# Interleaving the feed-forward stage with the attention stage inside a pipelined step: order of work on PE, ACT and DVE

A Trainium2 kernel in raw Bass, reviewed for correctness before it was run.

## The reference

~~~python
import numpy as np
import jax
import jax.numpy as jnp
def _softmax(x, axis=-1):
    return jax.nn.softmax(x, axis=axis)
def _gelu(x):
    return jax.nn.gelu(x, approximate=True)
def _silu(x):
    return jax.nn.silu(x)
def _sigmoid(x):
    return jax.nn.sigmoid(x)
def _layernorm(x, axis=-1, eps=1e-05):
    m = jnp.mean(x, axis=axis, keepdims=True)
    v = jnp.var(x, axis=axis, keepdims=True)
    return (x - m) / jnp.sqrt(v + eps)
def _scatter_add(tgt, idx, src, axis=0):
    return tgt.at[idx].add(src)
def _segment_sum(src, seg, n):
    return jax.ops.segment_sum(src, seg, n)
kernel_name = 'mk_xattn_ffn_d1_seqx_r4_ab06d1'
def setup_inputs(seed: int=0):
    np.random.seed(seed)
    _w = jnp.asarray
    def _rec_inputs():
        import jax
        import jax.numpy as jnp
        _rk = jax.random.key(seed)
        x = -0.0002928 + 1 * jax.random.normal(jax.random.fold_in(_rk, 1), (4, 1024, 256), jnp.float32)
        _lenS = 1024 - jax.random.randint(jax.random.fold_in(_rk, 7), (4,), 0, max(1, 1024 // 4) + 1, jnp.int32)
        _lenS2 = 64 - jax.random.randint(jax.random.fold_in(_rk, 8), (4,), 0, max(1, 64 // 4) + 1, jnp.int32)
        _ctx_1024P = jax.random.normal(jax.random.fold_in(_rk, 11), (4, 16, 256), jnp.float32)
        _ctx_1024c = jax.random.dirichlet(jax.random.fold_in(_rk, 511), 0.3 * jnp.ones((16,), jnp.float32), (4, 64))
        _ctx_1024t = jnp.einsum('bsk,bkd->bsd', _ctx_1024c, _ctx_1024P)
        _ctx_1024t = _ctx_1024t * jax.lax.rsqrt(jnp.mean(jnp.square(_ctx_1024t)) + 1e-12) * 0.953939
        ctx_1024 = -1.39393e-06 + 0.999914 * (_ctx_1024t + 0.3 * jax.random.normal(jax.random.fold_in(_rk, 611), (4, 64, 256), jnp.float32))
        _validS = jnp.arange(1024)[None, :] < _lenS[:, None]
        _validS2 = jnp.arange(64)[None, :] < _lenS2[:, None]
        _causal = jnp.tril(jnp.ones((1024, 1024), dtype=bool))
        mask_Bx1xSxS2_ik1 = jnp.where(jnp.broadcast_to(_validS2[:, None, None, :], (4, 1, 1024, 64)), 1, 0).astype(jnp.int32)
        return (x, ctx_1024, mask_Bx1xSxS2_ik1)
    x, ctx_1024, mask_Bx1xSxS2_ik1 = _rec_inputs()
    def _L0_xattn_setup():
        import jax, jax.numpy as jnp
        import numpy as np
        D_MODEL = 256
        H = 16
        D_K = D_MODEL // H
        B, S = (2, 512)
        key = jax.random.key(seed)
        ks = jax.random.split(key, 12)
        sd = 1.0 / np.sqrt(D_MODEL)
        return {'query': jax.random.normal(ks[0], (B, S, D_MODEL), dtype=jnp.float32), 'key': jax.random.normal(ks[1], (B, S, D_MODEL), dtype=jnp.float32), 'value': jax.random.normal(ks[2], (B, S, D_MODEL), dtype=jnp.float32), 'mask': jax.random.randint(ks[3], (B, 1, S, S), 0, 2, dtype=jnp.int32), 'Wq': jax.random.normal(ks[4], (D_MODEL, D_MODEL), dtype=jnp.float32) * sd, 'bq': jnp.zeros((D_MODEL,), dtype=jnp.float32), 'Wk': jax.random.normal(ks[5], (D_MODEL, D_K), dtype=jnp.float32) * sd, 'bk': jnp.zeros((D_K,), dtype=jnp.float32), 'Wv': jax.random.normal(ks[6], (D_MODEL, D_K), dtype=jnp.float32) * sd, 'bv': jnp.zeros((D_K,), dtype=jnp.float32), 'Wo': jax.random.normal(ks[7], (D_MODEL, D_MODEL), dtype=jnp.float32) * sd, 'bo': jnp.zeros((D_MODEL,), dtype=jnp.float32)}
    _L0_xattn_all = _L0_xattn_setup()
    _L0_xattn_in = {k: v for k, v in _L0_xattn_all.items() if k in ('Wq', 'bq', 'Wk', 'bk', 'Wv', 'bv', 'Wo', 'bo')}
    del _L0_xattn_all
    def _L0_ffn_setup():
        import jax, jax.numpy as jnp
        import numpy as np
        B, S, D = (4, 512, 256)
        P = 9
        DM = D // 4
        EPS = 1e-05
        def _mix(x, mix_kernel):
            xp = jnp.pad(x, ((0, 0), (1, 1), (0, 0)))
            return mix_kernel[0] * xp[:, :-2] + mix_kernel[1] * xp[:, 1:-1] + mix_kernel[2] * xp[:, 2:]
        def _layernorm(h, gamma, beta):
            mu = jnp.mean(h, axis=-1, keepdims=True)
            var = jnp.var(h, axis=-1, keepdims=True)
            return (h - mu) * jax.lax.rsqrt(var + EPS) * gamma + beta
        key = jax.random.key(seed)
        ks = jax.random.split(key, 12)
        sc_in = 1.0 / np.sqrt(D)
        sc_mid = 1.0 / np.sqrt(DM)
        return {'x': jax.random.normal(ks[0], (B, S, D), dtype=jnp.float32), 'mix_kernel': jax.random.normal(ks[1], (3, D), dtype=jnp.float32) * 0.5, 'W1': jax.random.normal(ks[2], (P, D, DM), dtype=jnp.float32) * sc_in, 'b1': jnp.zeros((P, DM), dtype=jnp.float32), 'W2': jax.random.normal(ks[3], (P, DM, D), dtype=jnp.float32) * sc_mid, 'b2': jnp.zeros((P, D), dtype=jnp.float32), 'Wo1': jax.random.normal(ks[4], (D, DM), dtype=jnp.float32) * sc_in, 'bo1': jnp.zeros((DM,), dtype=jnp.float32), 'Wo2': jax.random.normal(ks[5], (DM, P), dtype=jnp.float32) * sc_mid, 'bo2': jnp.zeros((P,), dtype=jnp.float32), 'gamma': jnp.ones((D,), dtype=jnp.float32), 'beta': jnp.zeros((D,), dtype=jnp.float32)}
    _L0_ffn_all = _L0_ffn_setup()
    _L0_ffn_in = {k: v for k, v in _L0_ffn_all.items() if k in ('mix_kernel', 'W1', 'b1', 'W2', 'b2', 'Wo1', 'bo1', 'Wo2', 'bo2', 'gamma', 'beta')}
    del _L0_ffn_all
    return {'x': x, 'ctx_1024': ctx_1024, 'mask_Bx1xSxS2_ik1': mask_Bx1xSxS2_ik1, 'L0_xattn_Wq': _L0_xattn_in['Wq'], 'L0_xattn_bq': _L0_xattn_in['bq'], 'L0_xattn_Wk': _L0_xattn_in['Wk'], 'L0_xattn_bk': _L0_xattn_in['bk'], 'L0_xattn_Wv': _L0_xattn_in['Wv'], 'L0_xattn_bv': _L0_xattn_in['bv'], 'L0_xattn_Wo': _L0_xattn_in['Wo'], 'L0_xattn_bo': _L0_xattn_in['bo'], 'L0_ffn_mix_kernel': _L0_ffn_in['mix_kernel'], 'L0_ffn_W1': _L0_ffn_in['W1'], 'L0_ffn_b1': _L0_ffn_in['b1'], 'L0_ffn_W2': _L0_ffn_in['W2'], 'L0_ffn_b2': _L0_ffn_in['b2'], 'L0_ffn_Wo1': _L0_ffn_in['Wo1'], 'L0_ffn_bo1': _L0_ffn_in['bo1'], 'L0_ffn_Wo2': _L0_ffn_in['Wo2'], 'L0_ffn_bo2': _L0_ffn_in['bo2'], 'L0_ffn_gamma': _L0_ffn_in['gamma'], 'L0_ffn_beta': _L0_ffn_in['beta']}
def reference(x, ctx_1024, mask_Bx1xSxS2_ik1, L0_xattn_Wq, L0_xattn_bq, L0_xattn_Wk, L0_xattn_bk, L0_xattn_Wv, L0_xattn_bv, L0_xattn_Wo, L0_xattn_bo, L0_ffn_mix_kernel, L0_ffn_W1, L0_ffn_b1, L0_ffn_W2, L0_ffn_b2, L0_ffn_Wo1, L0_ffn_bo1, L0_ffn_Wo2, L0_ffn_bo2, L0_ffn_gamma, L0_ffn_beta):
    import jax
    import jax.numpy as jnp
    def _L0_xattn_ref(query, key, value, mask, Wq, bq, Wk, bk, Wv, bv, Wo, bo):
        import jax, jax.numpy as jnp
        import numpy as np
        D_MODEL = 256
        H = 16
        D_K = D_MODEL // H
        B, S = (2, 512)
        b, s, _ = query.shape
        q = query @ Wq + bq
        k = key @ Wk + bk
        v = value @ Wv + bv
        q = q.reshape(b, s, H, D_K).transpose(0, 2, 1, 3)
        scores = jnp.einsum('bhqd,bkd->bhqk', q, k) / jnp.sqrt(jnp.float32(D_K))
        scores = jnp.where(mask == 0, jnp.float32(-1000000000.0), scores)
        attn = jax.nn.softmax(scores, axis=-1)
        x = jnp.einsum('bhqk,bkd->bhqd', attn, v)
        x = x.transpose(0, 2, 1, 3).reshape(b, s, H * D_K)
        return x @ Wo + bo
    def _L0_ffn_ref(x, mix_kernel, W1, b1, W2, b2, Wo1, bo1, Wo2, bo2, gamma, beta):
        import jax, jax.numpy as jnp
        import numpy as np
        B, S, D = (4, 512, 256)
        P = 9
        DM = D // 4
        EPS = 1e-05
        def _mix(x, mix_kernel):
            xp = jnp.pad(x, ((0, 0), (1, 1), (0, 0)))
            return mix_kernel[0] * xp[:, :-2] + mix_kernel[1] * xp[:, 1:-1] + mix_kernel[2] * xp[:, 2:]
        def _layernorm(h, gamma, beta):
            mu = jnp.mean(h, axis=-1, keepdims=True)
            var = jnp.var(h, axis=-1, keepdims=True)
            return (h - mu) * jax.lax.rsqrt(var + EPS) * gamma + beta
        x_mixed = _mix(x, mix_kernel)
        h = jnp.einsum('bsd,pdm->bspm', x_mixed, W1) + b1
        stacked_paths = jnp.einsum('bspm,pmd->bspd', h, W2) + b2
        scores = jnp.tanh(x_mixed @ Wo1 + bo1) @ Wo2 + bo2
        idx = jnp.argmax(scores, axis=-1)
        weights = jax.nn.one_hot(idx, P, dtype=stacked_paths.dtype)
        collapsed = jnp.einsum('bspd,bsp->bsd', stacked_paths, weights)
        return _layernorm(x + collapsed, gamma, beta)
    x = x + _L0_xattn_ref(_layernorm(x, axis=-1), ctx_1024, ctx_1024, mask_Bx1xSxS2_ik1, L0_xattn_Wq, L0_xattn_bq, L0_xattn_Wk, L0_xattn_bk, L0_xattn_Wv, L0_xattn_bv, L0_xattn_Wo, L0_xattn_bo)
    x = x + _L0_ffn_ref(_layernorm(x, axis=-1), L0_ffn_mix_kernel, L0_ffn_W1, L0_ffn_b1, L0_ffn_W2, L0_ffn_b2, L0_ffn_Wo1, L0_ffn_bo1, L0_ffn_Wo2, L0_ffn_bo2, L0_ffn_gamma, L0_ffn_beta)
    return x
_drawn_inputs = setup_inputs
def setup_inputs(seed=0):
    import zlib
    import numpy as np
    out = dict(_drawn_inputs(seed))
    spreads = {'L0_xattn_bq': (0.0, 0.1),
     'L0_xattn_bk': (0.0, 0.1),
     'L0_xattn_bv': (0.0, 0.1),
     'L0_xattn_bo': (0.0, 0.1),
     'L0_ffn_b1': (0.0, 0.1),
     'L0_ffn_b2': (0.0, 0.1),
     'L0_ffn_bo1': (0.0, 0.1),
     'L0_ffn_bo2': (0.0, 0.1),
     'L0_ffn_gamma': (1.0, 0.2),
     'L0_ffn_beta': (0.0, 0.1)}
    factors = {}
    for name, (base, spread) in spreads.items():
        noise = np.random.default_rng([zlib.crc32(name.encode()), seed]).standard_normal(out[name].shape)
        drawn = base * np.exp(spread * noise) if base else spread * noise
        out[name] = jnp.asarray(drawn.astype(out[name].dtype))
    for name, factor in factors.items():
        out[name] = (out[name] * factor).astype(out[name].dtype)
    return out
~~~

## The kernel before

This version passed the check below.

Parts that the change does not touch are left out, as marked.

~~~python
from contextlib import ExitStack
import numpy as np
import concourse.bass as bass
from concourse import mybir
F32 = mybir.dt.float32
F32R = mybir.dt.float32r
BF16 = mybir.dt.bfloat16
I32 = mybir.dt.int32
ALU = mybir.AluOpType
ACT = mybir.ActivationFunctionType
AX = mybir.AxisListType
P = 128
B, S, D = 4, 1024, 256
SK = 64
H, DK = 16, 16
NPATH, DM = 9, 64
CH = 512
NJ = S // CH
NT = CH // P
KD = D // P
NPAIR = H // 2
NM = 5
EPS = 1e-5
MASKED = -float(2.0 ** 100)
C_ID = 0
C_IB = C_ID + P
C_D4 = C_IB + P // 2
C_D2 = C_D4 + 4 * SK
C_MI = C_D2 + 2 * SK
C_SM = C_MI + CH // 2
C_E = C_SM + 2 * P // 2
C_BC = C_E + NPAIR * 32
C_VM = C_BC + KD * NT * P
C_IO = C_VM + 32
C_R = C_IO + NPATH + 1
C_N = C_R + NM * P // 2
# ... lines 37 to 64 left out
def layer_program(nc, x, ctx, mask, Wq, bq, Wk, bk, Wv, bv, Wo, bo, mixk, W1, b1, W2, b2,
                  Wo1, bo1, Wo2, bo2, gamma, beta, consts, out):
    with ExitStack() as stack:
        def sb(name, shape, dt=F32):
            return stack.enter_context(nc.sbuf_tensor(name, shape, dt))
        def sem(name):
            return stack.enter_context(nc.semaphore(name))
# ... lines 72 to 142 left out
        ps = stack.enter_context(nc.psum_tensor("ps", [P, 8, CH], F32))
# ... lines 144 to 173 left out
        s_st, s_e = sem("scoresT_in_psum"), sem("exp_done")
        s_o, s_dn, s_osb = sem("pv_in_psum"), sem("denominators_in_psum"), sem("pv_copied")
        s_rd, s_bc, s_oT = sem("denominators_inverted"), sem("inverse_spread"), sem("attn_normalised")
        s_wo, s_x1 = sem("wo_in_psum"), sem("x1_done")
# ... lines 178 to 180 left out
        s_mix1, s_mix2, s_xm = sem("mix_one_term"), sem("mix_two_terms"), sem("mixed")
        s_xmh, s_xml = sem("mixed_hi"), sem("mixed_lo")
        s_f, s_fa, s_fv = sem("ffn_slot_filled"), sem("ffn_slot_read_by_act"), sem("ffn_slot_read_by_dve")
        s_gmax, s_gcand, s_gidx, s_oh = sem("gate_max"), sem("gate_cand"), sem("gate_index"), sem("onehot")
# ... lines 185 to 203 left out
        NFA, NFV, NU = NM + 1, NM + 3, 2 * NM + 4
# ... lines 205 to 315 left out
        def _(pe):
# ... lines 317 to 421 left out
            def pv(b, j, front, f):
# ... lines 423 to 434 left out
                for p in range(NPAIR):
                    for k in range(NT):
                        mm = nc.tensor.matmul(ps[32 * k:32 * k + 32, 2, 0:P], cst[:, C_E + 32 * p:C_E + 32 * p + 32],
                                              e[:, p, k * P:(k + 1) * P], start=(p == 0), stop=(p == NPAIR - 1))
                mm.then_inc(s_dn, 1)
            def spread(b, j):
                pe.wait_ge(s_rd, at(b, NJ, j + 1))
# ... lines 442 to 464 left out
            def take_slot(b, j, use, L):
                if L is last:
                    if use == "h4":
                        pe.wait_ge(s_x2T, at(b, NJ * KD, NJ * KD))
                        pe.wait_ge(s_oT, at(b, NJ, NJ))
                    elif use[:3] == "rep":
                        pe.wait_ge(L.s_fa, min(int(use[3]) + 2, NM))
                    elif use == "w2a":
                        pe.wait_ge(L.s_fv, 1)
                    elif use == "w2b":
                        pe.wait_ge(L.s_fv, 2)
                else:
                    before = j * NU + L.uses.index(use) - 2
                    if before < 0:
                        pe.wait_ge(L.s_fv, L.read_by_dve(b, 0, 0))
                    else:
                        act = L.by_act[before % NU]
                        reads = sum(L.by_act[i % NU] == act for i in range(before + 1))
                        if act:
                            pe.wait_ge(L.s_fa, at(b, NJ * NFA, reads))
                        else:
                            pe.wait_ge(L.s_fv, L.first + at(b, NJ * NFV, reads))
                return ps[:, L.bank(j, use), :]
            def w1(b, j, m, L=usual):
                o = take_slot(b, j, f"h{m}", L)
                js, ms = slice(j * CH, (j + 1) * CH), slice(m * P, (m + 1) * P)
                pe.wait_ge(s_xmh, at(b, NJ * KD, (j + 1) * KD))
                two_pass(o, (lambda k: w1h[:, k, ms], lambda k: w1l[:, k, ms]), lambda k: xmh[:, k, js])
                pe.wait_ge(s_xml, at(b, NJ * KD, (j + 1) * KD))
                third_pass(o, lambda k: w1h[:, k, ms], lambda k: xml[:, k, js]).then_inc(L.s_f, 1)
            def gate(b, j, L=usual):
                o = take_slot(b, j, "gate", L)
                pe.wait_ge(L.s_fa, L.read_by_act(b, j, L.tanh))
                for k in range(NT):
                    mm = nc.tensor.matmul(o[:, k * NPATH:(k + 1) * NPATH], thT[DM:, k * P:(k + 1) * P],
                                          wo2[DM:, :], start=True, stop=True)
                mm.then_inc(L.s_f, 1)
            def onehot_transposed(b, j, L=usual):
                o = take_slot(b, j, "ohT", L)[0:NPATH + 1, 0:CH // 2].bitcast(BF16)
                pe.wait_ge(s_oh, at(b, NJ, j + 1))
                for k in range(NT):
                    mm = nc.tensor.transpose(o[:, k * P:(k + 1) * P], oh[:, k, :], ident_b[:, :])
                mm.then_inc(L.s_f, 1)
            def rep(b, j, m, L=usual):
                o = take_slot(b, j, f"rep{m}", L)
                if m == 0:
                    pe.wait_ge(L.s_fa, L.read_by_act(b, j, NFA))
                r = rows_of(m)
                nc.tensor.matmul(o[0:r, :], path_rows[0:NPATH + 1, m * P:m * P + r], ohT[0:NPATH + 1, :],
                                 start=True, stop=True).then_inc(L.s_f, 1)
            def w2_product(b, j, k, terms, L=usual):
                if k % 2 == 0 and terms == "hi":
                    take_slot(b, j, ("w2a", "w2b")[k // 2], L)
                o = ps[:, L.bank(j, ("w2a", "w2b")[k // 2]), (k % 2) * D:(k % 2 + 1) * D]
                ks = slice(k * P, (k + 1) * P)
                for m in range(NM):
                    r = rows_of(m)
                    if terms == "hi":
                        if k == 0:
                            pe.wait_ge(L.s_hh, L.count(b, j, NM, m + 1))
                        nc.tensor.matmul(o, L.hi(m, r)[:, ks], w2h[0:r, m, :], start=(m == 0), stop=False)
                        nc.tensor.matmul(o, L.hi(m, r)[:, ks], w2l[0:r, m, :], start=False, stop=False)
                    else:
                        if k == 0:
                            pe.wait_ge(L.s_hl, L.first + L.count(b, j, NM, m + 1))
                        mm = nc.tensor.matmul(o, L.lo(m, r)[:, ks], w2h[0:r, m, :], start=False, stop=(m == NM - 1))
                if k % 2 == 1 and terms == "lo":
                    mm.then_inc(L.s_f, 1)
            def w2_tiles(b, j, tiles, L=usual):
                for k in tiles:
                    w2_product(b, j, k, "hi", L)
                    w2_product(b, j, k, "lo", L)
            def step(n, front, f, after):
                banks = banks_for_max(n, f)
                fb = 0 if f else 6
                if n:
                    scores_transposed(*n, 0, front)
                if front:
                    wq(*front, fb)
                if n:
                    scores_transposed(*n, 1, front)
                if f:
                    w1(*f, 0)
                    w1(*f, 4)
                    w1(*f, 1)
                    gate(*f)
                if n:
                    pv(*n, front, f)
                if f:
                    w1(*f, 2)
                    w1(*f, 3)
                    onehot_transposed(*f)
                elif front:
                    scores_for_max(*front, 0, banks)
                    scores_for_max(*front, 1, banks)
                if n:
                    spread(*n)
                if f:
                    rep(*f, 0)
                    rep(*f, 1)
                    if front:
                        scores_for_max(*front, 0, banks)
                    rep(*f, 2)
                    if front:
                        scores_for_max(*front, 1, banks)
                elif front:
                    scores_for_max(*front, 2, banks)
                    scores_for_max(*front, 3, banks)
                if n:
                    project_out(*n, (0, 1))
                if f:
                    rep(*f, 3)
                    if front:
                        scores_for_max(*front, 2, banks)
                    rep(*f, 4)
                if n:
                    project_out(*n, (2, 3))
                if f and front:
                    scores_for_max(*front, 3, banks)
                if f:
                    w2_tiles(*f, (0, 1))
                if front:
                    negmax_transposed(*front, fb if n else 0, n)
                if f:
                    w2_tiles(*f, (2, 3))
                if after and not f:
                    t1(*after, 6)
                if n:
                    t2(*n, front)
                if after and f:
                    t1(*after, 0)
            context_transposed()
            keys()
            t1(0, 0, 6)
            values()
            pe.wait_ge(s_wqh, 1)
            pe.wait_ge(s_wql, 1)
            pe.wait_ge(s_rows, 16)
            step(None, (0, 0), None, (0, 1))
            pe.wait_ge(s_cst, 16)
            pe.wait_ge(s_wo_in, 32)
            step((0, 0), (0, 1), None, (1, 0))
            step((0, 1), (1, 0), None, (1, 1))
            for done in (s_w1h, s_w1l, s_w2h, s_w2l):
                pe.wait_ge(done, 1)
            with pe.Fori(1, B - 1) as r:
                step((r, 0), (r, 1), (r - 1, 0), (r + 1, 0))
                step((r, 1), (r + 1, 0), (r - 1, 1), (r + 1, 1))
            step((B - 1, 0), (B - 1, 1), (B - 2, 0), None)
            step((B - 1, 1), None, (B - 2, 1), None)
            f0, f1 = (B - 1, 0), (B - 1, 1)
            w1(*f0, 0)
            w1(*f0, 4)
            w1(*f0, 1)
            gate(*f0)
            w1(*f0, 2)
            w1(*f0, 3)
            onehot_transposed(*f0)
            w1(*f1, 4, last)
            rep(*f0, 0)
            rep(*f0, 1)
            rep(*f0, 2)
            w1(*f1, 0, last)
            rep(*f0, 3)
            w1(*f1, 1, last)
            rep(*f0, 4)
            gate(*f1, last)
            w1(*f1, 2, last)
            w1(*f1, 3, last)
            onehot_transposed(*f1, last)
            for m in range(NM):
                rep(*f1, m, last)
            w2_tiles(*f0, range(NT))
            w2_tiles(*f1, range(NT), last)
        @block.scalar
        def _(act):
            def load(dst, src, s):
                act.dma_start(dst, src).then_inc(s, 16)
            load(ctx_in, ctx.rearrange("b s d -> s b d"), s_ctx)
            load(wk[:, :, :], Wk.rearrange("(c p) n -> p c n", p=P), s_wk)
            load(wv[:, :, :], Wv.rearrange("(c p) n -> p c n", p=P), s_wk)
            load(bks[:, :], bk.rearrange("(h p o) -> h p o", h=1, o=1).broadcast_to([P // DK, DK, 1]), s_wk)
            load(bvs[:, :], row_broadcast(bv, DK), s_wk)
            load(wq32, Wq.rearrange("(c p) n -> p c n", p=P), s_wq)
            load(bqs[:, :], bq.rearrange("(c p) -> p c", p=P), s_wq)
            def wq_high():
                act.wait_ge(s_wq, 32)
                nc.scalar.activation(wqh[:, :, :], wq32, ACT.Copy).then_inc(s_wqh, 1)
            def split_ffn_weights():
                act.wait_ge(s_wf, 16 * WF_LOADS)
                nc.scalar.activation(w1h[:, :, :], w1_32, ACT.Copy).then_inc(s_w1h, 1)
                nc.scalar.activation(w2h[:, 0:4, :], w2_32[:, 0:4, :], ACT.Copy)
                r = DM + NPATH
                nc.scalar.activation(w2h[0:r, 4, :], w2_32[0:r, 4, :], ACT.Copy).then_inc(s_w2h, 1)
            def copies_t1(b, j, bank, first=False):
                act.wait_ge(s_mTp, at(b, NJ, j + 1))
                if not first:
                    act.wait_ge(s_st, at(b, NJ * NPAIR, (j - 1) * NPAIR))
                nc.scalar.activation(mT[:, j, :], bf16_bank(2), ACT.Copy).then_inc(s_mT, 1)
                act.wait_ge(s_qp, at(b, NJ * KD, j * KD))
                for c in range(KD):
                    act.wait_ge(s_xTp, at(b, NJ * KD, j * KD + c + 1))
                    nc.scalar.activation(xTh[:, c, :], ps[:, bank + c, :], ACT.Copy).then_inc(s_xTh, 1)
            def q_copy(b, j, bank):
                act.wait_ge(s_st, at(b, NJ * NPAIR, j * NPAIR))
                for m in range(KD):
                    act.wait_ge(s_qp, at(b, NJ * KD, j * KD + m + 1))
                    nc.scalar.activation(q[:, m, :], ps[:, bank + m, :], ACT.Identity, bias=bqs[:, m:m + 1]).then_inc(s_q, 1)
            def maxima(b, j, bank):
                act.wait_ge(s_nTp, at(b, NJ, j + 1))
                act.wait_ge(s_st, at(b, NJ * NPAIR, j * NPAIR))
                nc.scalar.activation(nmT[:, :], bf16_bank(bank), ACT.Copy).then_inc(s_nT, 1)
            def softmax_exp(b, j):
                act.wait_ge(s_dn, at(b, NJ, j))
                for i in range(4):
                    act.wait_ge(s_st, at(b, NJ * NPAIR, j * NPAIR + 2 * i + 2))
                    bank = 2 + 2 * (i % 2)
                    nc.scalar.activation(e[:, 2 * i:2 * i + 2, :], ps[:, bank:bank + 2, :], ACT.Exp).then_inc(s_e, 1)
            def pv_copy(b, j):
                act.wait_ge(s_o, at(b, NJ, j + 1))
                act.wait_ge(s_wo, at(b, 2 * NJ, 2 * j))
                nc.scalar.activation(osb[:, :, :], ps[:, 0:2, :], ACT.Copy).then_inc(s_osb, 1)
            def copy_t2(b, j):
                act.wait_ge(s_xm, at(b, NJ * KD, 0))
                for c in range(KD):
                    act.wait_ge(s_x2p, at(b, NJ * KD, j * KD + c + 1))
                    nc.scalar.activation(x2T[:, c, 1 + j * CH:1 + (j + 1) * CH], ps[:, c, :], ACT.Copy).then_inc(s_x2T, 1)
            def layernorm1_apply(b, j):
                act.wait_ge(s_xTp, at(b, NJ * KD, j * KD))
                act.wait_ge(s_ln1b, at(b, NJ, j + 1))
                for k in range(NT):
                    a = nc.scalar.activation(xh1[:, k, :], xin[:, j, k, :], ACT.Identity,
                                             bias=ln1[5][:, k:k + 1], scale=ln1[7][:, k:k + 1])
                a.then_inc(s_ln1, 1)
            def mixed_hi(b, j):
                for c in range(KD):
                    act.wait_ge(s_xm, at(b, NJ * KD, j * KD + c + 1))
                    nc.scalar.activation(xmh[:, c, j * CH:(j + 1) * CH], xm[:, c, :], ACT.Copy).then_inc(s_xmh, 1)
            def early_mixed_hi(b):
                for c in range(KD):
                    act.wait_ge(s_early, at(b, KD, c + 1))
                    nc.scalar.activation(xmh[:, c, 0:CH - 1], xm[:, c, 0:CH - 1], ACT.Copy).then_inc(s_earlyh, 1)
            def hidden(b, j, m, L=usual):
                act.wait_ge(L.s_f, L.filled(b, j, f"h{m}"))
                bank = L.bank(j, f"h{m}")
                if L is usual and m == 0:
                    act.wait_ge(s_hl, 1 + at(b, NJ * NM, j * NM))
                if m == 4:
                    if L is last:
                        act.wait_ge(s_dn, at(b, NJ, NJ))
                        act.wait_ge(s_f, usual.filled(b, 0, "gate"))
                    nc.scalar.activation(L.h(4, slice(0, DM)), ps[0:DM, bank, :], ACT.Identity, bias=b1s[0:DM, 4:5])
                    nc.scalar.activation(thT[DM:, :], ps[DM:, bank, :], ACT.Tanh, bias=b1s[DM:, 4:5]).then_inc(L.s_fa, 1)
                else:
                    nc.scalar.activation(L.h(m), ps[:, bank, :], ACT.Identity, bias=b1s[:, m:m + 1]).then_inc(L.s_fa, 1)
            def keep_xh2(b, j):
                act.wait_ge(s_yg, 1 + at(b, NJ, j))
                nc.scalar.activation(xh2f[:, :, :], xh2[:, j], ACT.Copy).then_inc(s_xh2f, 1)
            def onehot_copy(b, j, L=usual):
                act.wait_ge(L.s_f, L.filled(b, j, "ohT"))
                nc.scalar.activation(ohT[0:NPATH + 1, :], ps[0:NPATH + 1, L.bank(j, "ohT"), 0:CH // 2].bitcast(BF16),
                                     ACT.Copy).then_inc(L.s_fa, 1)
            def selected_hi(b, j, m, L=usual):
                act.wait_ge(L.s_fv, L.read_by_dve(b, j, m + 2))
                r = rows_of(m)
                nc.scalar.activation(L.hi(m, r), L.selected(m, r), ACT.Copy).then_inc(L.s_hh, 1)
            def step(n, front, f, after):
                if n:
                    softmax_exp(*n)
                if front:
                    q_copy(*front, 0 if f else 6)
                if f:
                    hidden(*f, 0)
                    hidden(*f, 4)
                if f:
                    hidden(*f, 1)
                if n:
                    pv_copy(*n)
                if f:
                    hidden(*f, 2)
                    hidden(*f, 3)
                    onehot_copy(*f)
                if f and f[1] == 0:
                    mixed_hi(f[0], 1)
                if f and n[1] == NJ - 1:
                    early_mixed_hi(n[0])
                if f:
                    keep_xh2(*f)
                if f:
                    for m in range(NM):
                        selected_hi(*f, m)
                if after:
                    layernorm1_apply(*after)
                if n and n[1] == 0 and not f:
                    split_ffn_weights()
                if front:
                    maxima(*front, 0 if f or not n else 6)
                if after and not f:
                    copies_t1(*after, 6)
                if n:
                    copy_t2(*n)
                if n and n[1] == NJ - 1 and not f:
                    early_mixed_hi(n[0])
                if after and f:
                    copies_t1(*after, 0)
            act.wait_ge(s_init, 1)
            nc.scalar.activation(tables[:, :], halfneg[:, :], ACT.Exp)
            wq_high()
            layernorm1_apply(0, 0)
            copies_t1(0, 0, 6, True)
            step(None, (0, 0), None, (0, 1))
            step((0, 0), (0, 1), None, (1, 0))
            step((0, 1), (1, 0), None, (1, 1))
            act.wait_ge(s_w1l, 1)
            act.wait_ge(s_w2l, 1)
            act.wait_ge(s_ones, 1)
            with act.Fori(1, B - 1) as r:
                step((r, 0), (r, 1), (r - 1, 0), (r + 1, 0))
                step((r, 1), (r + 1, 0), (r - 1, 1), (r + 1, 1))
            step((B - 1, 0), (B - 1, 1), (B - 2, 0), None)
            step((B - 1, 1), None, (B - 2, 1), None)
            f0, f1 = (B - 1, 0), (B - 1, 1)
            hidden(*f0, 0)
            hidden(*f0, 4)
            hidden(*f0, 1)
            mixed_hi(*f1)
            hidden(*f0, 2)
            hidden(*f0, 3)
            onehot_copy(*f0)
            keep_xh2(*f0)
            hidden(*f1, 4, last)
            selected_hi(*f0, 0)
            selected_hi(*f0, 1)
            hidden(*f1, 0, last)
            selected_hi(*f0, 2)
            hidden(*f1, 1, last)
            selected_hi(*f0, 3)
            selected_hi(*f0, 4)
            hidden(*f1, 2, last)
            hidden(*f1, 3, last)
            onehot_copy(*f1, last)
            for m in range(NM):
                selected_hi(*f1, m, last)
        @block.vector
        def _(dve):
            v = nc.vector
            def memsets():
                v.memset(x2T[:, :, 0:1], 0.0).then_inc(s_fv, 1)
                v.memset(x2T[:, :, S + 1:S + 2], 0.0)
                v.memset(oh[:, :, :], 0.0)
            def transposed_context_copied():
                dve.wait_ge(s_setup_pe, 1)
                for a in range(2):
                    ins = v.tensor_copy(ctxT[:, :, :, a, :], ps[:, 3, :].rearrange("p (c b s) -> p c b s", c=KD, b=B))
                ins.then_inc(s_setup_v, 1)
            def key_weights_repeated():
                dve.wait_ge(s_wk, 16 * WK_LOADS)
                v.tensor_copy(wk8[:, :, :].rearrange("p c (h d) -> p c h d", h=8),
                              wk[:, :, :].rearrange("p c (h d) -> p c h d", h=1).broadcast_to([P, KD, 8, DK])).then_inc(s_setup_v, 1)
            def keys():
                dve.wait_ge(s_setup_pe, 2)
                v.tensor_scalar(krep[:, :, :], ps[:, 4, 0:B * SK].rearrange("p (b s) -> p b s", b=B), bks[:, 0:1],
# ... lines 827 to 880 left out
            def normalise(dst, src, ln, s_r, s_done, count):
# ... lines 882 to 884 left out
                a.then_inc(s_done, 1)
            def layernorm1_stats(b, j):
                c = at(b, NJ, j + 1)
                dve.wait_ge(s_x[j], at(b, 16, 16))
# ... lines 889 to 893 left out
            def x_lo(b, j, bank):
# ... lines 895 to 898 left out
                a.then_inc(s_xTl, 1)
            def q_round(b, j):
                for m in range(KD):
                    dve.wait_ge(s_q, at(b, NJ * KD, j * KD + m + 1))
# ... lines 903 to 916 left out
            def invert(b, j):
                dve.wait_ge(s_dn, at(b, NJ, j + 1))
                v.reciprocal(rD[:, :], ps[:, 2, 0:P]).then_inc(s_rd, 1)
            def attn_normalise(b, j):
# ... lines 921 to 953 left out
                    dve.wait_ge(sems[1], n)
                    v.scalar_tensor_tensor(out=xm[:, c, m], in0=x2T[:, c, t + 2:t + 2 + last], scalar=mks[:, 2, c:c + 1],
                                           in1=xm[:, c, m], op0=ALU.mult, op1=ALU.add).then_inc(sems[2], 1)
            def second_mix(b):
                mix(b, 1, CH, (s_mix1, s_mix2, s_xm))
            def early_mix(b):
                mix(b, 0, CH - 1, (s_early1, s_early2, s_early))
            def last_column(b):
                col = slice(CH - 1, CH)
                dve.wait_ge(s_x2T, at(b, NJ * KD, NJ * KD))
                v.tensor_tensor(edge[:, :, :], x2T[:, :, CH - 1:CH + 2], mks[:, :, :].rearrange("p t c -> p c t"),
                                ALU.mult).then_inc(s_edge, 1)
                dve.wait_ge(s_edge, b + 1)
                v.tensor_reduce(xm[:, :, col], edge[:, :, :], AX.X, ALU.add).then_inc(s_xm, KD)
                dve.wait_ge(s_xm, at(b, NJ * KD, KD))
                v.tensor_copy(xmh[:, :, col], xm[:, :, col]).then_inc(s_xmh, KD)
                dve.wait_ge(s_xmh, at(b, NJ * KD, KD))
                dve.wait_ge(s_earlyl, at(b, KD, KD))
                v.tensor_tensor(xml[:, :, col], xm[:, :, col], xmh[:, :, col].bitcast(F32), ALU.subtract).then_inc(s_xml, KD)
            def mixed_lo(b, j):
                for c in range(KD):
                    dve.wait_ge(s_xmh, at(b, NJ * KD, j * KD + c + 1))
                    js = slice(j * CH, (j + 1) * CH)
                    v.tensor_tensor(xml[:, c, js], xm[:, c, :], xmh[:, c, js].bitcast(F32), ALU.subtract).then_inc(s_xml, 1)
            def argmax(b, j, L=usual):
                bank = L.bank(j, "gate")
                c = at(b, NJ, j + 1)
                dve.wait_ge(L.s_f, L.filled(b, j, "gate"))
                v.tensor_tensor(gs[:, :, :], ps[:, bank, 0:NT * NPATH].rearrange("p (k n) -> p k n", n=NPATH),
                                bo2s[:, :].rearrange("p (k n) -> p k n", k=1).broadcast_to([P, NT, NPATH]),
                                ALU.add).then_inc(L.s_fv, 1)
                dve.wait_ge(L.s_fv, L.read_by_dve(b, j, 1))
                v.tensor_reduce(gmax[:, :], gs[:, :, :], AX.X, ALU.max).then_inc(s_gmax, 1)
                dve.wait_ge(s_gmax, c)
                iota = cst[:, C_IO:C_IO + NPATH].rearrange("p (k n) -> p k n", k=1).broadcast_to([P, NT, NPATH])
                def per_tile(t):
                    return t[:, :].rearrange("p (k n) -> p k n", n=1).broadcast_to([P, NT, NPATH])
                v.tensor_tensor(cand[:, :, :], gs[:, :, :], per_tile(gmax), ALU.is_ge).then_inc(s_gcand, 1)
                dve.wait_ge(s_gcand, at(b, 2 * NJ, 2 * j + 1))
                v.tensor_tensor(gs[:, :, :], cand[:, :, :], iota, ALU.mult).then_inc(s_gcand, 1)
                dve.wait_ge(s_gcand, at(b, 2 * NJ, 2 * j + 2))
                v.tensor_reduce(gidx[:, :], gs[:, :, :], AX.X, ALU.min).then_inc(s_gidx, 1)
                dve.wait_ge(s_gidx, c)
                v.tensor_tensor(oh[:, :, 0:NPATH], iota, per_tile(gidx), ALU.is_equal).then_inc(s_oh, 1)
            def select(b, j, m, L=usual):
                dve.wait_ge(L.s_fa, L.read_by_act(b, j, min(m + 2, NM)))
                dve.wait_ge(L.s_f, L.filled(b, j, f"rep{m}"))
                r = rows_of(m)
                v.tensor_tensor(L.selected(m, r), L.h(m, slice(0, r)), ps[0:r, L.bank(j, f"rep{m}"), :],
                                ALU.mult).then_inc(L.s_fv, 1)
            def selected_lo(b, j, m, L=usual):
                dve.wait_ge(L.s_hh, L.count(b, j, NM, m + 1))
                r = rows_of(m)
                v.tensor_tensor(L.lo(m, r), L.selected(m, r), L.hi(m, r).bitcast(F32), ALU.subtract).then_inc(L.s_hl, 1)
            def residual(b, j, half, L=usual):
                c = at(b, NJ, j + 1)
                if half == 0 and L is usual:
                    dve.wait_ge(s_xh2f, c)
                use = ("w2a", "w2b")[half]
                dve.wait_ge(L.s_f, L.filled(b, j, use))
                k = 2 * half
                x = xh2f[:, k:k + 2, :] if L is usual else xh2[:, 1, k:k + 2, :]
                v.tensor_tensor(x, x, ps[:, L.bank(j, use), :].rearrange("p (k d) -> p k d", d=D), ALU.add).then_inc(L.s_fv, 1)
            def residual_stats(b, j, half, L=usual):
                c, k = at(b, NJ, j + 1), 2 * half
                dve.wait_ge(L.s_fv, L.read_by_dve(b, j, NFV - 1 + half))
                row_stats(L.x, ln3, (k, k + 1)).then_inc(s_ln3s, 1)
                if half:
                    variance(ln3, (s_ln3s, s_ln3h, s_ln3p, s_ln3v), c, 2 * c)
            def layernorm3_apply(b, j):
                c = at(b, NJ, j + 1)
                normalise(lambda k: xh2f[:, k, :], lambda k: xh2f[:, k, :], ln3, s_ln3r, s_ln3, c)
            def step(n, front, f, after):
                banks = banks_for_max(n, f)
                if after and not f:
                    layernorm1_stats(*after)
                if front:
                    q_round(*front)
                if f and f[1] == 0:
                    second_mix(f[0])
                if f and n[1] == NJ - 1:
                    early_mix(n[0])
                if f:
                    argmax(*f)
                if n:
                    invert(*n)
                if after and f:
                    layernorm1_stats(*after)
                if f:
                    select(*f, 0)
                elif front:
                    take_max(*front, 0, banks)
                    take_max(*front, 1, banks)
                if n:
                    attn_normalise(*n)
                if f:
                    select(*f, 1)
                    select(*f, 2)
                    if front:
                        take_max(*front, 0, banks)
                        take_max(*front, 1, banks)
                    select(*f, 3)
                    select(*f, 4)
                    if front:
                        take_max(*front, 2, banks)
                    if n:
                        x1_stats(*n, 0)
                    if front:
                        take_max(*front, 3, banks)
                        split_max(*front)
                else:
                    if front:
                        take_max(*front, 2, banks)
                        take_max(*front, 3, banks)
                        split_max(*front)
                    if n:
                        x1_stats(*n, 0)
                if n:
                    x1_stats(*n, 1)
                    layernorm2_apply(*n, f)
                if f:
                    residual(*f, 0)
                    residual_stats(*f, 0)
                    residual(*f, 1)
                if f:
                    residual_stats(*f, 1)
                if f and n[1] == NJ - 1:
                    last_column(n[0])
                if n and not front:
                    second_mix(n[0])
                if after:
                    x_lo(*after, 0 if f else 6)
                if f:
                    layernorm3_apply(*f)
                elif n and n[1] == NJ - 1:
                    dve.wait_ge(s_wf, 16 * WF_LOADS)
                    early_mix(n[0])
                    last_column(n[0])
            transposed_context_copied()
            layernorm1_stats(0, 0)
            memsets()
            key_weights_repeated()
            keys()
            wq_lo()
            x_lo(0, 0, 6)
            values()
            step(None, (0, 0), None, (0, 1))
            step((0, 0), (0, 1), None, (1, 0))
            ffn_weights_lo()
            step((0, 1), (1, 0), None, (1, 1))
            with dve.Fori(1, B - 1) as r:
                step((r, 0), (r, 1), (r - 1, 0), (r + 1, 0))
                step((r, 1), (r + 1, 0), (r - 1, 1), (r + 1, 1))
            step((B - 1, 0), (B - 1, 1), (B - 2, 0), None)
            step((B - 1, 1), None, (B - 2, 1), None)
            f0, f1 = (B - 1, 0), (B - 1, 1)
            v.memset(e[DM:, 4, :], 1.0).then_inc(s_lones, 1)
            dve.wait_ge(s_lones, 1)
            argmax(*f0)
            mixed_lo(*f1)
            select(*f0, 0)
            select(*f0, 1)
            selected_lo(*f0, 0)
            select(*f0, 2)
# ... lines 1118 to 1144 left out
        def _(pool):
# ... lines 1146 to 1157 left out
            def value_operand(b):
                pool.wait_ge(s_setup_v, 4)
                pool.wait_ge(s_cst, 16)
                pool.wait_ge(s_dn, at(b, NJ, 0))
                g.tensor_tensor(vd[:, :].rearrange("p (h d) -> p h d", h=2), vall[:, bass.ds(b, 1), :].broadcast_to([P, 2, DK]),
                                cst[:, C_VM:C_VM + 32].rearrange("p (h d) -> p h d", h=2), ALU.mult).then_inc(s_km, 1)
# ... lines 1164 to 1205 left out
            def selected_lo(b, j, m):
                pool.wait_ge(s_hh, usual.count(b, j, NM, m + 1))
                r = rows_of(m)
                g.tensor_tensor(usual.lo(m, r), usual.selected(m, r), usual.hi(m, r).bitcast(F32), ALU.subtract).then_inc(s_hl, 1)
            def step(n, front, f, after):
                if f:
                    add_beta(*f)
                if n:
                    add_bo(*n, f)
                if front and front[1] == 0:
                    operands(front[0])
                if after:
                    rstd1(*after)
                if f and f[1] == 0:
                    mixed_lo(f[0], 1)
# ... lines 1221 to 1257 left out
WK_LOADS = 4
WF_LOADS = KD + 1 + 4 + 3 + 4
_PREFIX = ("L0_xattn_", "L0_ffn_")
_ATTN = ["Wq", "bq", "Wk", "bk", "Wv", "bv", "Wo", "bo"]
_FFN = ["mix_kernel", "W1", "b1", "W2", "b2", "Wo1", "bo1", "Wo2", "bo2", "gamma", "beta"]
def kernel(**inputs):
# ... lines 1264 to 1269 left out
    args = [nc.dram_tensor(f"in_{n}", a.shape, mybir.dt.from_np(a.dtype), kind="ExternalInput").ap()
            for n, a in arrays.items()]
    out = nc.dram_tensor("out_0", (B, S, D), F32, kind="ExternalOutput").ap()
# ... lines 1273 to 1276 left out
~~~

## The change

Each step of the pipeline runs attention for one chunk, the front half of the next chunk and the feed-forward block of an earlier chunk. The change issues the first W1 product between the two halves of the transposed scores and splits the softmax exponentials into quarters, with the hidden-layer reads placed between them. The mixing work moves ahead of the query rounding on DVE, and its high-part copies move ahead of `pv_copy` on ACT, so the engines wait less on each other. The arithmetic and the semaphores stay the same; only the program order of three engines changes.

~~~diff
--- before.py
+++ after.py
@@ -538,14 +538,15 @@
                 banks = banks_for_max(n, f)
                 fb = 0 if f else 6
                 if n:
                     scores_transposed(*n, 0, front)
+                if f:
+                    w1(*f, 0)
                 if front:
                     wq(*front, fb)
                 if n:
                     scores_transposed(*n, 1, front)
                 if f:
-                    w1(*f, 0)
                     w1(*f, 4)
                     w1(*f, 1)
                     gate(*f)
                 if n:
@@ -673,11 +674,12 @@
             def maxima(b, j, bank):
                 act.wait_ge(s_nTp, at(b, NJ, j + 1))
                 act.wait_ge(s_st, at(b, NJ * NPAIR, j * NPAIR))
                 nc.scalar.activation(nmT[:, :], bf16_bank(bank), ACT.Copy).then_inc(s_nT, 1)
-            def softmax_exp(b, j):
-                act.wait_ge(s_dn, at(b, NJ, j))
-                for i in range(4):
+            def softmax_exp(b, j, quarters):
+                if quarters[0] == 0:
+                    act.wait_ge(s_dn, at(b, NJ, j))
+                for i in quarters:
                     act.wait_ge(s_st, at(b, NJ * NPAIR, j * NPAIR + 2 * i + 2))
                     bank = 2 + 2 * (i % 2)
                     nc.scalar.activation(e[:, 2 * i:2 * i + 2, :], ps[:, bank:bank + 2, :], ACT.Exp).then_inc(s_e, 1)
             def pv_copy(b, j):
@@ -729,26 +731,31 @@
                 r = rows_of(m)
                 nc.scalar.activation(L.hi(m, r), L.selected(m, r), ACT.Copy).then_inc(L.s_hh, 1)
             def step(n, front, f, after):
                 if n:
-                    softmax_exp(*n)
+                    softmax_exp(*n, (0, 1))
+                if f:
+                    hidden(*f, 0)
                 if front:
                     q_copy(*front, 0 if f else 6)
-                if f:
-                    hidden(*f, 0)
+                if n:
+                    softmax_exp(*n, (2,))
+                if f:
                     hidden(*f, 4)
+                if n:
+                    softmax_exp(*n, (3,))
                 if f:
                     hidden(*f, 1)
-                if n:
-                    pv_copy(*n)
-                if f:
-                    hidden(*f, 2)
-                    hidden(*f, 3)
-                    onehot_copy(*f)
                 if f and f[1] == 0:
                     mixed_hi(f[0], 1)
                 if f and n[1] == NJ - 1:
                     early_mixed_hi(n[0])
+                if n:
+                    pv_copy(*n)
+                if f:
+                    hidden(*f, 2)
+                    hidden(*f, 3)
+                    onehot_copy(*f)
                 if f:
                     keep_xh2(*f)
                 if f:
                     for m in range(NM):
@@ -1026,20 +1033,20 @@
             def step(n, front, f, after):
                 banks = banks_for_max(n, f)
                 if after and not f:
                     layernorm1_stats(*after)
-                if front:
-                    q_round(*front)
                 if f and f[1] == 0:
                     second_mix(f[0])
                 if f and n[1] == NJ - 1:
                     early_mix(n[0])
+                if front:
+                    q_round(*front)
                 if f:
                     argmax(*f)
-                if n:
-                    invert(*n)
                 if after and f:
                     layernorm1_stats(*after)
+                if n:
+                    invert(*n)
                 if f:
                     select(*f, 0)
                 elif front:
                     take_max(*front, 0, banks)
~~~

## The check

The check is the build for the chip, then a run in the instruction-level simulator with its race detector on. The run must end, and the outputs must be finite and agree with the reference within bounds. The ways it can end:

A. it passes
B. a data race: two accesses to the same memory (SBUF, PSUM or DRAM) that nothing orders, a PSUM bank conflict among them
C. a semaphore race: a wait that different increments can meet, or an increment or clear that is not ordered with a wait and can change what the wait sees
D. deadlock or hang: instructions wait on each other for ever, whether the build finds the cycle, the simulator stops, or the run times out
E. NaN or inf turns up in an output or on the way
F. wrong values: finite, but they differ from the reference by more than the check allows
G. a read of memory that was never written or still holds another tile's data, or an access out of bounds
H. the build refuses the kernel: no space, an operand or instruction that the hardware rules do not allow, or a check of the builder such as low-precision accumulation
I. the chip stops the program with an error

## The review, before the run

**W1's first product and `xmh` (least trusted).** `w1` waits `s_xmh` before `two_pass`, then waits `s_xml` only before `third_pass`. For chunk 0 of a batch, `s_xmh` is raised by `last_column`, whose copy writes only column CH-1. Columns 0..CH-2 come from ACT's `early_mixed_hi`, which raises `s_earlyh`; the visible PE code never waits on it. `last_column` waits `s_earlyl` only after it has raised `s_xmh`, so for `w1` that wait protects `xml` and `third_pass` alone.

In steps that have `f`, this is still ordered. ACT runs `early_mixed_hi` before `copy_t2`, and `last_column` waits `s_x2T` for the whole batch before raising `s_xmh`.

The step `((0,1), (1,0), None, (1,1))` has no `f`, and there ACT runs `copy_t2(*n)` first and `early_mixed_hi(n[0])` last. `s_x2T` = 4 then says nothing about `early_mixed_hi(0)`. DVE runs `early_mix(0)` and then `last_column(0)`, and `s_xmh` reaches 2 after three tiny operations. Meanwhile ACT may still be writing 511 columns of `xmh[:, 1]`.

The consumer is `w1(0,0,0)` in the first loop trip, with n=(1,0) and f=(0,0).
- Before the change it followed `scores_transposed(*n, 1, front)`. That half reuses banks 2..5, so it must wait for exponentials 0 and 1 of (1,0). ACT issues those after `early_mixed_hi(0)`, which supplied the missing order.
- After the change it follows only the first score half, which ACT's next exponentials themselves wait for. That half can depend on `maxima` or `copies_t1` of the previous step, both before `early_mixed_hi(0)` on ACT.
- `take_slot` asks only `s_fv` >= 1, and the weight waits before the loop are older still.

So the reads of `xmh[:, k, 0:511]` by `two_pass` are unordered against ACT's writes. The k=0 products may give ACT time to finish, so the values could still be right, but no semaphore ensures it. The body of `scores_transposed` is not shown; only an unusual wait there would close this.

**PSUM bank of h0.** In that same trip, banks 6 and 7 held xT(1,1), and `wq`'s wait on `x_lo` no longer comes first. `s_xmh` = 2 comes from `last_column(0)`, after `x_lo(1,1)` in DVE order, and `x_lo` needs ACT's xTh. Safe. Later trips are covered by the `s_fv` wait on the residual reads.

**Exponentials and `q_copy`.** `q_copy(front)` needs all eight score pairs of n. Pairs 4..7 need only exponentials 0 and 1, which ACT issues first. No cycle. `s_dn` is checked once, at quarter 0, before any write of `e`. `pv` needs every quarter, so later users of banks 2..5 remain behind the exponentials.

**Hidden and gate.** `hidden(f,0)` needs only w1(0) and, through `s_hl`, the `selected_lo` of earlier chunks. `hidden(f,4)` follows exponential 2, whose scores PE issues before w1(4). `gate` needs `s_fa` from h4. No cycle. The counts stay at NFA = 6 and NFV = 8 per chunk.

**Earlier `mixed_hi` and `early_mixed_hi`.** Both still follow `hidden(f,0)`, whose `s_f` wait proves that PE finished the previous chunk's reads of the overwritten half. DVE now produces their inputs first in the step.

**`xm` reuse.** `second_mix` is protected by `last_column`'s wait on `s_earlyl`. `early_mix` already ran without a `q_round` before it in the last step of the passing version, so its guards must be explicit.

**`layernorm1_stats` before `invert`.** The ln1 buffers stay guarded through `argmax`: the gate depends on this step's tanh, after ACT's previous `layernorm1_apply`. PE needs the inverse only at `spread`, after the one-hot transpose, so no cycle is visible.

**Numerics, shapes and dtypes** are untouched.

Chances: A 17%, B 70%, C 2%, D 4%, E 2%, F 2%, G 2%, H 0.5%, I 0.5%.
Forecast: B.

## The result

The version failed with a data race.

~~~text
RaceCondition: Single-core race (core 0)
READ(xmh) without proper synchronization with prior op WRITE(xmh) which is Activation instruction #64, but this READ is only synchronized with Activation instructions through #63.
Prior Instruction I-2370 : ACT Activation wait:S[early_mixed]>=1 out=[dt.float32r@xmh_set:[[2048, 128], [1, 511]]] in=[dt.float32@xm_set:[[1024, 128], [1, 511]], 0, 1, 0] func=ActivationFunctionType.Copy  update:S[early_hi]++1
Current Instruction I-672 :  PE Matmult wait:S[mixed_hi]>=R[PE_tmp_669] out=[dt.float32@ps_set+3072:[[4096, 128], [1, 512]]] in=[dt.float32r@xmh_set:[[2048, 128], [1, 512]], dt.float32r@w1h_set:[[1280, 128], [1, 128]]] start_tensor_calc=True stop_tensor_calc=False tile_size=(128, 128) tile_position=(0, 0) 
~~~

## The repair

A later version passed the same check. Against the failing version:

~~~diff
--- before.py
+++ after.py
@@ -967,21 +967,21 @@
                 mix(b, 0, CH - 1, (s_early1, s_early2, s_early))
             def last_column(b):
                 col = slice(CH - 1, CH)
                 dve.wait_ge(s_x2T, at(b, NJ * KD, NJ * KD))
                 v.tensor_tensor(edge[:, :, :], x2T[:, :, CH - 1:CH + 2], mks[:, :, :].rearrange("p t c -> p c t"),
                                 ALU.mult).then_inc(s_edge, 1)
                 dve.wait_ge(s_edge, b + 1)
                 v.tensor_reduce(xm[:, :, col], edge[:, :, :], AX.X, ALU.add).then_inc(s_xm, KD)
                 dve.wait_ge(s_xm, at(b, NJ * KD, KD))
+                dve.wait_ge(s_earlyl, at(b, KD, KD))
                 v.tensor_copy(xmh[:, :, col], xm[:, :, col]).then_inc(s_xmh, KD)
                 dve.wait_ge(s_xmh, at(b, NJ * KD, KD))
-                dve.wait_ge(s_earlyl, at(b, KD, KD))
                 v.tensor_tensor(xml[:, :, col], xm[:, :, col], xmh[:, :, col].bitcast(F32), ALU.subtract).then_inc(s_xml, KD)
             def mixed_lo(b, j):
                 for c in range(KD):
                     dve.wait_ge(s_xmh, at(b, NJ * KD, j * KD + c + 1))
                     js = slice(j * CH, (j + 1) * CH)
                     v.tensor_tensor(xml[:, c, js], xm[:, c, :], xmh[:, c, js].bitcast(F32), ALU.subtract).then_inc(s_xml, 1)
             def argmax(b, j, L=usual):
                 bank = L.bank(j, "gate")
                 c = at(b, NJ, j + 1)
~~~

## Why

**The fault.** `last_column` raises `s_xmh` before the first 511 columns of `xmh` for chunk 0 are known to be written:

`v.tensor_copy(xmh[:, :, col], xm[:, :, col]).then_inc(s_xmh, KD)`

This copy writes only column CH-1. Columns 0..510 are written by ACT in `early_mixed_hi`, which raises `s_earlyh`. Yet `w1` takes `s_xmh` as leave to read the whole chunk: `pe.wait_ge(s_xmh, at(b, NJ * KD, (j + 1) * KD))`, which is 2 for batch 0, chunk 0. One increment by KD = 2 meets it.

**Where the order was missing.** The step before the loop, `step((0, 1), (1, 0), None, (1, 1))`, has no `f`. There ACT runs `copy_t2(*n)` and then, last, `early_mixed_hi(n[0])`. DVE runs `early_mix` and then `last_column`, whose wait on `s_x2T` >= 4 covers the two `copy_t2` calls and nothing after them.

**The message.**
- The write waits on `S[early_mixed]>=1`, a literal, so it is `early_mixed_hi(0)` with c = 0.
- The read waits on a register, so it lies in the loop. It writes offset 3072 = 6 * 512, bank 6, and reads `xmh` from offset 0 with `start_tensor_calc=True`. That is the first product of `w1(r-1, 0, 0)`. Batch 0 makes it the trip r = 1.
- The numbers agree with a count of ACT's code: 7 loads, 9 activations before the first step, then 10, 20 and 17 in the three steps up to the second `copy_t2`. That gives 63. `early_mixed_hi(0)`, c = 0, is 64. The count assumes that the tool numbers loads too. On that reading, PE's knowledge of ACT ends at the fourth `s_x2T` increment, the one `last_column` waits for.

**What the change did.** It moved `w1(*f, 0)` ahead of `wq(*front, fb)` and `scores_transposed(*n, 1, front)`. In the passing version one of these had, by its own waits, put PE behind `early_mixed_hi(0)`. The likely one is the second score half: it reuses banks that ACT's exponentials of (1,0) read, and ACT issues those after `early_mixed_hi(0)`. Both bodies are left out, so which wait it was is not settled. The old order was in any case a side effect of other work, not part of `s_xmh`.

**The repair.** It moves one line, `dve.wait_ge(s_earlyl, at(b, KD, KD))`, above the `tensor_copy` that raises `s_xmh`. By its name, `s_earlyl` marks the low parts of the early columns as done. A low part is `xm` minus `xmh`, so it needs ACT's write first. The chain then runs ACT, `s_earlyh`, the low-part work, `s_earlyl`, DVE, `s_xmh`, PE. The raiser of `s_earlyl` is left out, but the passing run shows that the chain closes.

This is a cure. `s_xmh` now means that every column is there, wherever PE places `w1`. The wait still stands before the `xml` write, so that guard is kept. All the reordering stays in the repaired version, so the early `w1` is sound once the semaphore is. The ACT and DVE moves are not needed to explain the fault; no run of the PE move alone is shown.

A wait on `s_earlyh` in PE before chunk 0's `two_pass` should also work (not run).

## On a chip

It could do harm: the Trainium skill's page "Trainium Architecture — The Big Picture" says that the engines run in parallel and that unsynchronised access to the same memory is a real hazard. If PE came early, the `h0` part of the hidden layer of chunk 0 of batch 0 would be computed from old bytes of `xmh`, and wrong values could follow. Whether PE does come early on a chip is not shown; it rests on timing alone.

## The review in hindsight

The review was right and named the buffer, both engines and the trip. The deciding step was to ask which columns each raiser of `s_xmh` vouches for: `last_column` "writes only column CH-1", the rest come from `early_mixed_hi`, and the `s_earlyl` wait stands after the increment. It then found the one step in which ACT's order does not help, `step((0, 1), (1, 0), None, (1, 1))`, and saw that `s_x2T` = 4 "says nothing about `early_mixed_hi(0)`". The tool's limit of #63 fits that boundary.

Its account of why the old version passed, through the exponentials of (1,0), rests on the body of `scores_transposed`. The review said that this body is not shown and that only an unusual wait there would close the race. The failed run shows that no wait before the moved `w1` closed it. No real flaw in the path to the letter.

## What to carry to other kernels

Where a buffer is filled in pieces by different engines, check that the semaphores its reader waits on cover every piece, not just the last small one. When a change moves a read earlier, list the waits it used to stand behind and ask which of them ordered it by accident. Check the steps around the loop separately: here the step before the loop ran the same calls in another order, and only there was the order missing.
